# A change to a kernel

A Trainium2 kernel in raw Bass. Each change is traced through the code before it is run; then its result is given, and at the end why.

## The inputs

From the reference program:

~~~python
kernel_name = 'mk_vit_tower_d1_tok_img512_r4_a8257f'
~~~

The reference program's inputs, by name, type and shape:

~~~text
x: float32 [64, 3, 224, 224]
L0_tok_W: float32 [128, 2352]
L0_tok_b: float32 [128]
L0_tok_class_token: float32 [1, 128]
L0_tok_pos_embed: float32 [65, 128]
L0_attn_w_qkv: float32 [384, 128]
L0_attn_w_agg: float32 [128, 128]
L0_attn_b_agg: float32 [128]
L0_ffn_router_w: float32 [128, 4]
L0_ffn_router_b: float32 [4]
L0_ffn_enc_w1: float32 [4, 128, 256]
L0_ffn_enc_b1: float32 [4, 256]
L0_ffn_enc_w2: float32 [4, 256, 256]
L0_ffn_enc_b2: float32 [4, 256]
L0_ffn_enc_g: float32 [4, 256]
L0_ffn_enc_beta: float32 [4, 256]
L0_ffn_attn_in_w: float32 [4, 256, 768]
L0_ffn_attn_in_b: float32 [4, 768]
L0_ffn_attn_out_w: float32 [4, 256, 256]
L0_ffn_attn_out_b: float32 [4, 256]
L0_ffn_lstm_wi_f: float32 [4, 256, 1024]
L0_ffn_lstm_wh_f: float32 [4, 256, 1024]
L0_ffn_lstm_b_f: float32 [4, 1024]
L0_ffn_lstm_wi_b: float32 [4, 256, 1024]
L0_ffn_lstm_wh_b: float32 [4, 256, 1024]
L0_ffn_lstm_b_b: float32 [4, 1024]
L0_ffn_sig_w1: float32 [4, 512, 256]
L0_ffn_sig_b1: float32 [4, 256]
L0_ffn_sig_w2: float32 [4, 256, 256]
L0_ffn_sig_b2: float32 [4, 256]
L0_ffn_tan_w1: float32 [4, 512, 256]
L0_ffn_tan_b1: float32 [4, 256]
L0_ffn_tan_w2: float32 [4, 256, 256]
L0_ffn_tan_b2: float32 [4, 256]
L0_ffn_dec_w1: float32 [4, 256, 256]
L0_ffn_dec_b1: float32 [4, 256]
L0_ffn_dec_w2: float32 [4, 256, 128]
L0_ffn_dec_b2: float32 [4, 128]
L0_ffn_dec_g: float32 [4, 128]
L0_ffn_dec_beta: float32 [4, 128]
~~~

## The kernel

This version passes the check below. Parts that the changes do not touch are left out, as marked.

~~~python
from contextlib import ExitStack
import concourse.bass as bass
from concourse import mybir
F32 = mybir.dt.float32
F16 = mybir.dt.float16
I32 = mybir.dt.int32
ALU = mybir.AluOpType
ACT = mybir.ActivationFunctionType
AX = mybir.AxisListType
ds = bass.ds
P = 128
IMAGES, CHANNELS, GRID, PATCH = 64, 3, 8, 28
ROWS = CHANNELS * PATCH
SIDE = GRID * PATCH
SEQ = GRID * GRID + 1
TOKENS = IMAGES * SEQ
HID = 128
D = 256
KD = D // P
EXPERTS = 4
HEAD = 16
EPS = 1e-5
BASE = 4
SCALE = HEAD ** -0.5
GROUP = 4
UNIT = GROUP * SEQ
WIDE = 416
# ... lines 28 to 38 left out
    def sem(name):
        made.append(ctx.enter_context(nc.semaphore(tag + name)))
        return made[-1]
# ... lines 42 to 69 left out
def tokens_stage(nc, ps, io, h0, ident):
# ... lines 71 to 74 left out
    WHOLE = 21
# ... lines 76 to 79 left out
        sb = lambda name, shape: ctx.enter_context(nc.sbuf_tensor(name, shape, F32))
        sem, made = semaphores(nc, ctx)
# ... lines 82 to 87 left out
        bias = sb("tok_bias", [P, 1])
# ... lines 89 to 93 left out
        turned, kept, padded = sem("w_turned"), sem("w_kept"), sem("rows_padded")
        packed_act, packed_dve = sem("packed_by_act"), sem("packed_by_dve")
        summed, stored, cls_done = sem("tok_summed"), sem("tok_stored"), sem("cls_done")
# ... lines 97 to 211 left out
        sb = lambda name, shape: ctx.enter_context(nc.sbuf_tensor(tag + name, shape, F32))
        sem, made = semaphores(nc, ctx, tag)
        center = sb("center", [P, P])
        mean = sb("mean", [P, P])
        eps = sb("eps", [P, 1])
        xc = sb("xc", [P, 2, WIDE])
        sq = sb("sq", [P, 2, WIDE])
# ... lines 219 to 222 left out
        squared, varied, rooted = sem("squared"), sem("varied"), sem("rooted")
        inverted, normed, spilled = sem("inverted"), sem("normed"), sem("spilled")
# ... lines 225 to 297 left out
class Attention:
    UNITS = IMAGES // GROUP
    HALF = 4
    CLS = 32
    def __init__(self, nc, ctx, make_sem, tag, C, split=False):
        sb = lambda name, shape, dt=F32: ctx.enter_context(nc.sbuf_tensor(tag + name, shape, dt))
        self.split = split
        self.passes = PASSES if split else ((0, 0),)
        sem = lambda name: make_sem(tag + name)
# ... lines 307 to 336 left out
        self.after = [self.order[s * per:(s + 1) * per] for s in range(self.steps)]
# ... lines 338 to 389 left out
    def pe_piece(self, pe, ps, w_in, unit, par, idx):
        C = self.C
        kind, m = self.order[idx]
        bank = ps[:, 6 + idx % 2, :]
# ... lines 394 to 486 left out
        for odd in range(2):
# ... lines 488 to 502 left out
    def dve_run(self, dve, base, ps, src, extra=None):
# ... lines 504 to 548 left out
    def act_piece(self, act, ps, bias_q, factor, unit, par, idx):
        C = self.C
        kind, m = self.order[idx]
        act.wait_ge(self.piece_done, BASE + unit * self.pieces + idx + 1)
        bank = ps[:, 6 + idx % 2, :]
# ... lines 554 to 565 left out
    def act_run(self, act, base, ps, bias_q, bias_o, store_o, factor=1.0):
# ... lines 567 to 614 left out
        sb = lambda name, shape: ctx.enter_context(nc.sbuf_tensor(name, shape, F32))
        sem, made = semaphores(nc, ctx)
        att = Attention(nc, ctx, sem, "a1_", 1)
        rows = sb("a1_rows", [P, 4, HID])
        cols = sb("a1_cols", [P, 4, P])
        bias = sb("a1_bias", [P, 1])
        loaded, turned, kept = sem("a1_loaded"), sem("a1_w_turned"), sem("a1_w_kept")
# ... lines 622 to 654 left out
        sb = lambda name, shape: ctx.enter_context(nc.sbuf_tensor(name, shape, F32))
        ident = sb("ident", [P, P])
# ... lines 657 to 664 left out
NVEC = 16
def experts_stage(nc, ps, io, z2_dram, x_dram, peak_dram):
    with ExitStack() as ctx:
        sb = lambda name, shape: ctx.enter_context(nc.sbuf_tensor(name, shape, F32))
        sem, made = semaphores(nc, ctx)
        ident = sb("x_ident", [P, P])
# ... lines 671 to 675 left out
        vec = sb("x_vec", [P, NVEC])
# ... lines 677 to 682 left out
        w_in = ctx.enter_context(nc.sbuf_tensor("w_in", [P, KD, 2, 3 * D], F16))
# ... lines 684 to 690 left out
        factor = sb("x_factor", [P, 1])
# ... lines 692 to 695 left out
        b2c = sb("b2c", [P, KD])
        in_b = sb("in_b", [P, 3 * KD])
        out_b = sb("out_b", [P, KD])
        mean = sb("x_mean", [P, P])
        eps = sb("x_eps", [P, 1])
        h1 = sb("x_h1", [P, 2, KD, WIDE])
        hc = sb("x_hc", [P, RING, KD, WIDE])
        sq = sb("x_sq", [P, 2, KD, WIDE])
# ... lines 704 to 708 left out
        gained, measured, most_turned, most_shared, sizing, w_high, w_low = [
            sem("x_" + n) for n in ("gained", "measured", "most_turned", "most_shared", "sizing", "w_high", "w_low")]
        SIZING = 6
        consts, z_in, id_zero, id_done, ones = (sem("x_consts"), sem("x_z_in"), sem("x_id_zero"), sem("x_id_done"),
                                                sem("x_ones"))
# ... lines 714 to 717 left out
        squared, varied, rooted, inverted, h_ready = (sem("x_squared"), sem("x_varied"), sem("x_rooted"),
                                                      sem("x_inverted"), sem("x_h_ready"))
# ... lines 720 to 932 left out
def lstm_stage(nc, ps, io, x_dram, peak_dram, mem_dram):
    HALF = IMAGES
# ... lines 935 to 937 left out
    GROUPS = EXPERTS * 2
# ... lines 939 to 941 left out
    with ExitStack() as ctx:
        sb = lambda name, shape, dt=F32: ctx.enter_context(nc.sbuf_tensor(name, shape, dt))
        sem, made = semaphores(nc, ctx)
        ident = sb("l_ident", [P, P])
        ones = sb("l_ones", [3, P])
        peak = sb("l_peak", [P, EXPERTS, UNITS])
        w = sb("l_w", [P, EXPERTS, 2, 2 * KD, 2, G4], F16)
        bias = sb("l_bias", [P, EXPERTS, G4])
# ... lines 950 to 964 left out
        s1 = sb("l_s1", [P, 1])
        total = sb("l_total", [P, 1])
        scale = sb("l_scale", [P, GROUPS, 2])
# ... lines 968 to 973 left out
        measured, most_turned, most_shared, sizing, scaled, w_high, w_low = [
            sem("l_" + n) for n in ("measured", "most_turned", "most_shared", "sizing", "scaled", "w_high", "w_low")]
        summed, biased, gated, ig_done, fc_done, cell_done, squashed, h_done, turned, h_high, h_low = [
# ... lines 977 to 996 left out
        def _(sp):
# ... lines 998 to 1033 left out
        def _(pool):
# ... lines 1035 to 1044 left out
        def _(pe):
            def products(t, e, first):
# ... lines 1047 to 1052 left out
                for kk in range(last + 1):
                    if kk == KD:
                        pe.wait_ge(h_low, BASE + v - EXPERTS + 1)
                    for turn_, (a, b) in enumerate(PASSES):
                        for n in range(2):
                            for d in range(2):
                                lhsT = xs[:, PAR(t, first), a, d, e, kk, :] if kk < KD else hs[:, e, a, d, kk - KD, :]
                                mm = pe.matmul(ps[d * HALF:(d + 1) * HALF, 2 * z + n, :], lhsT,
# ... lines 1061 to 1063 left out
            def turn(t, e):
                v = t * EXPERTS + e
                for x in (e, e + 1):
                    pe.wait_ge(h_done, BASE + v + x - e + 1)
                    for k in range(KD):
                        mm = pe.transpose(ps[:, 6 + x % 2, k * P:(k + 1) * P], hid[:, x, k * P:(k + 1) * P], ident[:, :])
# ... lines 1070 to 1097 left out
        def _(dve):
# ... lines 1099 to 1110 left out
            for g in range(GROUPS):
                e, d = g // 2, g % 2
                rows = slice(d * HALF, (d + 1) * HALF)
# ... lines 1114 to 1144 left out
            def update(t, e, first, par, last):
# ... lines 1146 to 1171 left out
                dve.tensor_tensor(hid[:, e, :], gz[:, 2 * D:3 * D], tc[:, :], ALU.mult).then_inc(h_done, 1)
# ... lines 1173 to 1187 left out
        def _(act):
            def high_x(t, par, e):
                act.wait_ge(x_in, BASE + (t + 1) * 32)
                act.activation(xs[:, par, 0, :, e], x[:, :, e], ACT.Identity, scale=x_scale[:, e:e + 1]).then_inc(x_high, 1)
            def keep_h(v, e, t):
                act.wait_ge(turned, BASE + v + 1)
                if t is not None:
                    act.wait_ge(saved[e], BASE + t * 32)
                act.activation(hs[:, e, 0], now_h(e), ACT.Identity, scale=TOP).then_inc(h_high, 1)
            def squash(t, e, par, last):
                v, z = t * EXPERTS + e, e % 2
                act.wait_ge(biased, BASE + v + 1)
                act.activation(gates[:, z, 0:3 * D], gates[:, z, 0:3 * D], ACT.Sigmoid).then_inc(gated, 1)
                act.activation(gates[:, z, 3 * D:4 * D], gates[:, z, 3 * D:4 * D], ACT.Tanh).then_inc(gated, 1)
                act.wait_ge(cell_done, BASE + v + 1)
                act.wait_ge(h_done, BASE + v)
                act.activation(tc[:, :], cell[:, e, :], ACT.Tanh).then_inc(squashed, 1)
# ... lines 1205 to 1207 left out
            for q in range(MATRICES):
                e, d, j = q // 4, q // 2 % 2, q % 2
                act.wait_ge(sizing, BASE + SIZING * (q // 2 + 1))
                act.activation(stage[q % STAGES][:, :, :], stage[q % STAGES][:, :, :], ACT.Identity,
                               scale=scale[:, q // 2, j:j + 1]).then_inc(scaled, 1)
                act.wait_ge(scaled, BASE + q + 1)
                act.copy(w[:, e, d, KD * j:KD * (j + 1), 0, :], stage[q % STAGES][:, :, :]).then_inc(w_high, 1)
# ... lines 1215 to 1232 left out
            with act.Fori(0, TRIPS - 1) as i:
# ... lines 1234 to 1237 left out
HEAD_VECTORS = dict(sig_b1=(0, KD), sig_b2=(2, KD), tan_b1=(4, KD), tan_b2=(6, KD), dec_b1=(8, KD), dec_b2=(10, 1),
                    dec_g=(11, 1), dec_beta=(12, 1))
NHEAD = 13
def head_stage(nc, ps, io, h1_dram, z2_dram, mem_dram, out):
# ... lines 1242 to 1253 stand in the diff
            at += k * width
        raw = sb("h_raw", [P, 2, at])
        w = sb("h_w", [P, EXPERTS, 2, at], F16)
        OURS = PLACE["s2"][0]
        NW = len(PLACE)
# ... lines 1259 to 1267 left out
        factor = sb("h_factor", [P, EXPERTS, NW])
        bias1 = sb("h_bias1", [P, EXPERTS, 3, KD])
        d2_sum = sb("h_d2_sum", [P, KD])
        d2_mean = sb("h_d2_mean", [P, KD])
        vec_rows = sb("h_vec_rows", [EXPERTS * NHEAD, P])
# ... lines 1273 to 1280 stand in the diff
        rs1 = sb("h_rs1", [P, KD, W])
        rt1 = sb("h_rt1", [P, KD, W])
        rs1s, rt1s, ggs, rd1s = [sb(n, [P, 2, KD, W], F16) for n in ("h_rs1s", "h_rt1s", "h_ggs", "h_rd1s")]
        gs = sb("h_gs", [P, KD, W])
# ... lines 1285 to 1310 stand in the diff
                                    "w_low", "w_low2")]
        mem_in = [sem(f"h_mem_in{q}") for q in range(2)]
        out_done, vec_turned, vec_kept = sem("h_out_done"), sem("h_vec_turned"), sem("h_vec_kept")
        block = open_block(nc, ctx, made)
        E = EXPERTS
# ... lines 1316 to 1322 stand in the diff
            for name, (at, k) in HEAD_VECTORS.items():
                sp.dma_start(vec_rows[E * at:E * (at + k), :],
# ... lines 1325 to 1330 stand in the diff
                                 mem_dram[e, d][ds(c * TC, TC)].rearrange("t f q k b -> f t (q k b)")).then_inc(mem_in[e % 2], 16)
            NAMES = dict(s1="sig_w1", t1="tan_w1", d1="dec_w1", s2="sig_w2", t2="tan_w2", d2="dec_w2")
            for e in range(E):
# ... lines 1334 to 1336 left out
                for name, (at, k, width) in PLACE.items():
                    sp.dma_start(raw[:, e % 2, at:at + k * width].rearrange("p (k n) -> p k n", n=width),
                                 io[NAMES[name]][e].rearrange("(k p) n -> p k n", p=P)).then_inc(raw_in[e % 2], 16)
                if e == 1:
                    load_mem(0, 0)
                    load_mem(0, 1)
                    sp.dma_start(h1[:, :], z2_dram).then_inc(z2_in, 16)
            sp.wait_ge(z2_sorted, BASE + 1)
            sp.dma_start(h1[:, :], h1_dram).then_inc(h1_in, 16)
# ... lines 1346 to 1419 stand in the diff
            pe.wait_ge(vec_kept, BASE + len(HEAD_VECTORS))
            for e in range(E):
                at, _ = HEAD_VECTORS["dec_b2"]
                mm = pe.matmul(ps[:, 0, e:e + 1], mean[:, :], vec[:, e, at:at + 1], start=True, stop=True)
            mm.then_inc(prep_pe, 1)
            for e in range(E):
                pe.wait_ge(measured, BASE + e + 1)
# ... lines 1427 to 1433 stand in the diff
            pe.wait_ge(id_done, BASE + 1)
            def group(name, e, m, bank, moving):
                at, nk, width = PLACE[name]
                for k in range(nk):
                    for turn_, (a, b) in enumerate(PASSES):
                        here = at + k * width + m * P
                        mm = pe.matmul(ps[:, bank, 0:W], w[:, e, b, here:here + P], moving(k, a),
                                       start=(k == 0 and turn_ == 0), stop=(k == nk - 1 and turn_ == 2))
                mm.then_inc(S[name + "_done"], 1)
            part_of = lambda split: lambda k, a: split[:, a, k, :]
            def decode_first(p, e):
# ... lines 1445 to 1459 stand in the diff
                    q = e % 2
                    pe.wait_ge(mem_in[q], BASE + (c * 2 + e // 2 + 1) * 32)
                    mv = lambda k, a, q=q: mem[:, q, k // KD, :, a, k % KD, :]
# ... lines 1463 to 1524 stand in the diff
            for e in range(E):
                here = raw[:, e % 2]
                dve.wait_ge(raw_in[e % 2], BASE + (e // 2 + 1) * 16 * NW)
                at, k, width = PLACE["d2"]
                d2 = here[:, at:at + k * width].rearrange("p (k n) -> p k n", n=width)
                dve.tensor_reduce(d2_sum[:, :], d2, AX.X, ALU.add).then_inc(centred, 1)
                dve.wait_ge(centred, BASE + 3 * e + 1)
                dve.tensor_scalar(d2_mean[:, :], d2_sum[:, :], 1.0 / P, None, ALU.mult).then_inc(centred, 1)
                dve.wait_ge(centred, BASE + 3 * e + 2)
                dve.tensor_tensor(d2, d2, d2_mean[:, :].unsqueeze(2).broadcast_to([P, k, width]), ALU.subtract).then_inc(centred, 1)
# ... lines 1535 to 1559 left out
                then(dve.scalar_tensor_tensor(out=factor[:, e, 0:3], in0=power[:, 0:3], scalar=1.0 / TOP,
                                              in1=inv_power[:, NW:NW + 3], op0=ALU.mult, op1=ALU.mult), after=False)
                then(dve.scalar_tensor_tensor(out=factor[:, e, 3:NW], in0=power[:, 3:NW], scalar=1.0 / TOP / TOP,
                                              in1=SECOND(power), op0=ALU.mult, op1=ALU.mult))
                for n, name in enumerate(HIDDEN):
                    at, k = HEAD_VECTORS[name]
                    then(dve.tensor_scalar(bias1[:, e, n, :], vec[:, e, at:at + k], r_scale[:, n:n + 1], None, ALU.mult), after=False)
# ... lines 1567 to 1569 left out
            low_w(E - 1)
            def high(name, n, scaled, split, readers):
# ... lines 1572 to 1614 stand in the diff
                dve.scalar_tensor_tensor(out=gg[:, :, :], in0=gs[:, :, :], scalar=TOP, in1=gt[:, :, :],
                                         op0=ALU.mult, op1=ALU.mult).then_inc(S["gated"], 1)
# ... lines 1617 to 1664 stand in the diff
            def leave(n, e, name, banks, dst, bias, func):
                for m, bank in banks:
                    act.wait_ge(S[name + "_done"], BASE + n * KD + m + 1)
                    at = order.index(name)
                    act.activation(dst[:, m, :], ps[:, bank, 0:W], func, bias=bias(m),
                                   scale=factor[:, e, at:at + 1]).then_inc(S[name + "_kept"], 1)
            def hidden(n, e, name, banks, dst):
                act.wait_ge(S[name + "_split"], BASE + n)
                leave(n, e, name, banks, dst, lambda m: bias1[:, e, order.index(name), m:m + 1], ACT.Relu)
# ... lines 1674 to 1706 stand in the diff
                    if not (first and e == 0):
                        hidden(n - 1, (e - 1) % E, "d1", ((0, 6), (1, 7)), rd1)
# ... lines 1709 to 1717 stand in the diff
                for n, (at, k, width) in enumerate(PLACE.values()):
                    act.wait_ge(sizing, BASE + SIZING * (e + 1))
                    act.activation(raw[:, e % 2, at:at + k * width], raw[:, e % 2, at:at + k * width], ACT.Identity,
# ... lines 1721 to 1737 stand in the diff
    experts = {name[len("L0_ffn_"):]: ap for name, ap in inputs.items() if name.startswith("L0_ffn_")}
    scratch = lambda name, *shape: nc.dram_tensor(name, shape, F32).ap()
    h1 = scratch("h1_scratch", P, TOKENS)
    z2 = scratch("z2_scratch", P, TOKENS)
    x = scratch("x_scratch", EXPERTS, SEQ, P, KD, IMAGES)
    peak = scratch("peak_scratch", P, EXPERTS * IMAGES // GROUP)
    mem = nc.dram_tensor("mem_scratch", (EXPERTS, 2, SEQ, P, 2, KD, IMAGES), F16).ap()
    with nc.psum_tensor("banks", [P, 8, 512], F32) as ps:
        stages(nc, ps, first, experts, inputs, h1, z2, x, peak, mem, out)
def stages(nc, ps, first, experts, inputs, h1, z2, x, peak, mem, out):
# ... lines 1748 to 1773 left out
~~~

## The check

Each version is built for the chip and then run in the instruction-level simulator with its race detector on. The run must end, and the outputs must be finite and agree with the reference within bounds. A version can fail by a data race, a semaphore race, a deadlock, NaN or inf, wrong values, a read of memory that it has not written, or a refusal by the build. The simulator fills memory that was never written with NaN and refuses most reads of bytes that still belong to an earlier tile.

## Change 1, to the kernel above

~~~diff
--- before.py
+++ after.py
@@ -1242,12 +1242,14 @@
     TC = 5
     W = TC * IMAGES
     CHUNKS = SEQ // TC
+    BLOCKS = -(-W // P)
+    WT = BLOCKS * P
     with ExitStack() as ctx:
         sb = lambda name, shape, dt=F32: ctx.enter_context(nc.sbuf_tensor(name, shape, dt))
         sem, made = semaphores(nc, ctx)
         ident = sb("h_ident", [P, P])
         h1 = sb("h_h1", [P, TOKENS])
-        z2s = sb("h_z2s", [P, SEQ, IMAGES])
+        z2s = sb("h_z2s", [P, SEQ + 1, IMAGES])
         PLACE, at = {}, 0
         for name, k, width in (("s1", 2 * KD, D), ("t1", 2 * KD, D), ("d1", KD, D), ("s2", KD, D), ("t2", KD, D), ("d2", KD, P)):
             PLACE[name] = (at, k, width)
@@ -1273,8 +1275,9 @@
         vec = sb("h_vec", [P, EXPERTS, NHEAD])
         b2c = sb("h_b2c", [P, EXPERTS])
         rw = sb("h_rw", [P, EXPERTS])
-        rwb = sb("h_rwb", [P, EXPERTS, P])
         rb = sb("h_rb", [P, EXPERTS])
+        gain = sb("h_gain", [P, EXPERTS, P])
+        beta = sb("h_beta", [P, EXPERTS, P])
         mean = sb("h_mean", [P, P])
         eps = sb("h_eps", [P, 1])
         mem = sb("h_mem", [P, 2, 2, TC, 2, KD, IMAGES], F16)
@@ -1285,26 +1288,30 @@
         gt = sb("h_gt", [P, KD, W])
         gg = sb("h_gg", [P, KD, W])
         rd1 = sb("h_rd1", [P, KD, W])
-        dc = sb("h_dc", [P, EXPERTS, W])
-        sq = sb("h_sq", [P, W])
-        var = sb("h_var", [P, EXPERTS, W])
-        y = sb("h_y", [P, EXPERTS, W])
-        PAIRS_OUT = -(-TC // 2)
-        acc = sb("h_acc", [P, PAIRS_OUT * P])
-        logit = sb("h_logit", [P, EXPERTS, W])
-        lg = sb("h_lg", [P, EXPERTS, W])
-        lmax = sb("h_lmax", [P, W])
-        lsum = sb("h_lsum", [P, W])
-        linv = sb("h_linv", [P, W])
-        rows = sb("h_rows", [P, PAIRS_OUT, P])
+        dc = sb("h_dc", [P, WT])
+        residual = sb("h_residual", [P, WT])
+        sq = sb("h_sq", [P, BLOCKS, P])
+        squares = sb("h_squares", [P, BLOCKS, EXPERTS])
+        deviation = sb("h_deviation", [P, BLOCKS, EXPERTS])
+        inverse = sb("h_inverse", [P, BLOCKS, EXPERTS])
+        share = sb("h_share", [P, BLOCKS, EXPERTS])
+        weight = sb("h_weight", [P, BLOCKS, EXPERTS])
+        dcg = sb("h_dcg", [P, EXPERTS, BLOCKS, P])
+        acc = sb("h_acc", [P, BLOCKS, P])
+        logit = sb("h_logit", [P, CHUNKS * BLOCKS, EXPERTS])
+        shares = sb("h_shares", [P, CHUNKS * BLOCKS, EXPERTS])
+        lmax = sb("h_lmax", [P, CHUNKS * BLOCKS])
+        lsum = sb("h_lsum", [P, CHUNKS * BLOCKS])
+        linv = sb("h_linv", [P, CHUNKS * BLOCKS])
+        rows = sb("h_rows", [P, BLOCKS, P])
         names = ("s1_done s1_kept t1_done t1_kept s2_done s2_kept t2_done t2_kept d1_done d1_kept d2_done d2_kept "
-                 "squared var_done var_kept gated logits logits_kept paired lmaxed lshifted lexped lsummed linverted "
-                 "s1_high t1_high d1_high g_high s1_split t1_split d1_split g_split "
-                 "rooted inverted normed scaled stepped divided mixed turned rows_kept")
+                 "gated s1_high t1_high d1_high g_high s1_split t1_split d1_split g_split "
+                 "dc_turned residual squared summed gained rooted inverted shared weighed stepped h1_turned rows_kept")
         S = {n: sem("h_" + n) for n in names.split()}
         v_in, z2_in, h1_in, id_zero, id_done, ones, prep, prep_pe = [
             sem("h_" + n) for n in ("v_in", "z2_in", "h1_in", "id_zero", "id_done", "ones", "prep", "prep_pe")]
-        z2_sorted = sem("h_z2_sorted")
+        z2_sorted, dc_zeroed, routed, softened = [
+            sem("h_" + n) for n in ("z2_sorted", "dc_zeroed", "routed", "softened")]
         raw_in = [sem(f"h_raw_in{q}") for q in range(2)]
         centred, measured, most_turned, most_shared, sizing, w_scaled, w_high, w_low, w_low2 = [
             sem("h_" + n) for n in ("centred", "measured", "most_turned", "most_shared", "sizing", "w_scaled", "w_high",
@@ -1316,7 +1323,7 @@
         HIDDEN = ("sig_b1", "tan_b1", "dec_b1")
         SECOND = lambda a: a[:, NW:NW + 3]
         SIZING = 13
-        tiles = lambda a: a.rearrange("p (t b) -> p t b", b=IMAGES)
+        LOADED = len(HEAD_VECTORS) + 2 + 2 * E
         major = lambda a: a.rearrange("p (b s) -> p s b", s=SEQ)
         @block.sync
         def _(sp):
@@ -1325,6 +1332,9 @@
                              io[name].rearrange("e (k p) -> (e k) p", p=P)).then_inc(v_in, 16)
             sp.dma_start(rw[:, :], io["router_w"]).then_inc(v_in, 16)
             sp.dma_start(rb[:, :], io["router_b"].partition_broadcast(P)).then_inc(v_in, 16)
+            for e in range(E):
+                sp.dma_start(gain[:, e, :], io["dec_g"][e].partition_broadcast(P)).then_inc(v_in, 16)
+                sp.dma_start(beta[:, e, :], io["dec_beta"][e].partition_broadcast(P)).then_inc(v_in, 16)
             def load_mem(c, e):
                 for d in range(2):
                     sp.dma_start(mem[:, e % 2, d].rearrange("p t q k b -> p t (q k b)"),
@@ -1346,74 +1356,65 @@
             for e in range(2, E):
                 sp.wait_ge(S["t1_done"], BASE + (e - 1) * KD)
                 load_mem(0, e)
+            def rows_out(c):
+                sp.wait_ge(S["rows_kept"], BASE + c + 1)
+                here = out[:, ds(c * TC, TC), :]
+                for odd in range(2):
+                    sp.dma_start(here[:, odd:TC:2, :],
+                                 rows[odd * IMAGES:(odd + 1) * IMAGES, 0:(TC + 1 - odd) // 2, :]).then_inc(out_done, 16)
             with sp.Fori(0, CHUNKS - 1) as i:
                 for e in range(E):
                     sp.wait_ge(S["t1_done"], BASE + ((i + 1) * E + e - 1) * KD)
                     load_mem(i + 1, e)
+                rows_out(i)
+            rows_out(CHUNKS - 1)
+            sp.wait_ge(out_done, BASE + CHUNKS * 32)
         @block.gpsimd
         def _(pool):
             make_identity(pool, ident, id_zero, id_done)
             pool.memset(mean[:, :], 1.0 / P).then_inc(ones, 1)
             pool.memset(eps[:, :], EPS).then_inc(ones, 1)
             pool.memset(units[:, :], 1.0).then_inc(ones, 1)
-            pool.memset(acc[:, :], 0.0).then_inc(ones, 1)
-            pool.wait_ge(ones, BASE + 4)
+            pool.memset(dc[:, W:WT], 0.0).then_inc(ones, 1)
+            pool.memset(z2s[:, SEQ, :], 0.0).then_inc(ones, 1)
+            pool.memset(residual[:, W:WT], 0.0).then_inc(ones, 1)
+            pool.wait_ge(ones, BASE + 6)
             pool.wait_ge(id_done, BASE + 1)
             for e in range(E):
                 if e == 2:
                     pool.wait_ge(z2_in, BASE + 16)
-                    pool.tensor_copy(z2s[:, :, :], major(h1[:, :])).then_inc(z2_sorted, 1)
+                    pool.tensor_copy(z2s[:, 0:SEQ, :], major(h1[:, :])).then_inc(z2_sorted, 1)
                 pool.wait_ge(w_high, BASE + e + 1)
                 pool.tensor_tensor(w[:, e, 1, 0:OURS], raw[:, e % 2, 0:OURS], w[:, e, 0, 0:OURS], ALU.subtract).then_inc(w_low, 1)
             def low(name, n, scaled, split):
                 pool.wait_ge(S[name + "_high"], BASE + n + 1)
                 pool.tensor_tensor(split[:, 1], scaled[:, :, :], split[:, 0], ALU.subtract).then_inc(S[name + "_split"], 1)
-            def mix(c, e):
-                n = c * (E - 1) + e
-                if e == 1:
-                    pool.wait_ge(S["turned"], BASE + c)
-                else:
-                    pool.wait_ge(S["stepped"], BASE + n - 1)
-                pool.wait_ge(S["scaled"], BASE + c * E + e + 1)
-                pool.tensor_tensor(acc[:, 0:W], y[:, 0, :] if e == 1 else acc[:, 0:W], y[:, e, :],
-                                   ALU.add).then_inc(S["stepped"], 1)
-            def finish(c):
-                pool.wait_ge(S["stepped"], BASE + (c + 1) * (E - 1))
-                pool.wait_ge(S["linverted"], BASE + c + 1)
-                pool.tensor_tensor(acc[:, 0:W], acc[:, 0:W], linv[:, :], ALU.mult).then_inc(S["divided"], 1)
-                pool.wait_ge(S["divided"], BASE + c + 1)
-                pool.tensor_tensor(tiles(acc[:, 0:W]), tiles(acc[:, 0:W]), major(h1[:, :])[:, ds(c * TC, TC), :],
-                                   ALU.add).then_inc(S["mixed"], 1)
-            def chunk(c, first):
-                for e in range(E):
-                    n = c * E + e
-                    prev = not (first and e == 0)
-                    if prev:
-                        low("g", n - 1, gg, ggs)
-                    if not first and e == 3:
-                        mix(c - 1, 1)
-                    low("s1", n, rs1, rs1s)
-                    if prev:
-                        low("d1", n - 1, rd1, rd1s)
-                    if not first and e == 3:
-                        mix(c - 1, 2)
-                    low("t1", n, rt1, rt1s)
-                if not first:
-                    mix(c - 1, 3)
-                    finish(c - 1)
-            chunk(0, True)
+            def take_residual(c):
+                pool.wait_ge(S["h1_turned"], BASE + c)
+                pool.tensor_copy(residual[:, 0:W].rearrange("p (t b) -> p t b", b=IMAGES),
+                                 major(h1[:, :])[:, ds(c * TC, TC), :]).then_inc(S["residual"], 1)
+            def round_(n, prev):
+                if prev:
+                    low("g", n - 1, gg, ggs)
+                low("s1", n, rs1, rs1s)
+                if prev:
+                    low("d1", n - 1, rd1, rd1s)
+                low("t1", n, rt1, rt1s)
+            for e in range(E):
+                round_(e, e > 0)
             pool.wait_ge(h1_in, BASE + 16)
             with pool.Fori(0, CHUNKS - 1) as i:
-                chunk(i + 1, False)
+                for e in range(E):
+                    round_((i + 1) * E + e, True)
+                    if e == 0:
+                        take_residual(i)
             low("g", CHUNKS * E - 1, gg, ggs)
+            take_residual(CHUNKS - 1)
             low("d1", CHUNKS * E - 1, rd1, rd1s)
-            for e in range(1, E):
-                mix(CHUNKS - 1, e)
-            finish(CHUNKS - 1)
         @block.tensor
         def _(pe):
-            pe.wait_ge(ones, BASE + 3)
-            pe.wait_ge(v_in, BASE + 16 * (len(HEAD_VECTORS) + 2))
+            pe.wait_ge(ones, BASE + 6)
+            pe.wait_ge(v_in, BASE + 16 * LOADED)
             pe.wait_ge(id_done, BASE + 1)
             pe.transpose(ps[:, 1, 0:E * NHEAD], vec_rows[:, :],
                          ident[0:E * NHEAD, 0:E * NHEAD]).then_inc(vec_turned, 1)
@@ -1427,7 +1428,15 @@
                 pe.transpose(ps[0:NW + 3, 2, 0:P], most[:, e, :], ident[:, :]).then_inc(most_turned, 1)
                 pe.wait_ge(sizing, BASE + SIZING * e + 2)
                 pe.matmul(ps[:, 3, 0:NW + 3], units[:, :], diag[:, :], start=True, stop=True).then_inc(most_shared, 1)
-            pe.wait_ge(prep, BASE + 2)
+            pe.wait_ge(prep, BASE + 1)
+            pe.wait_ge(z2_sorted, BASE + 1)
+            tokens = z2s[:, :, :].rearrange("p s b -> p (s b)")
+            for c in range(CHUNKS):
+                for j in range(BLOCKS):
+                    at = c * W + j * P
+                    mm = pe.matmul(ps[:, 5, (c * BLOCKS + j) * E:(c * BLOCKS + j + 1) * E], tokens[:, at:at + P], rw[:, :],
+                                   start=True, stop=True)
+            mm.then_inc(routed, 1)
             pe.wait_ge(sizing, BASE + SIZING * E)
             pe.wait_ge(w_low, BASE + E)
             pe.wait_ge(w_low2, BASE + E)
@@ -1445,15 +1454,22 @@
                 pe.wait_ge(S["g_split"], BASE + p + 1)
                 pe.wait_ge(S["d2_kept"], BASE + p)
                 group("d1", e, 0, 6, part_of(ggs))
-                pe.wait_ge(S["var_kept"], BASE + p)
+                pe.wait_ge(S["gained"], BASE + p)
                 group("d1", e, 1, 7, part_of(ggs))
             def decode_second(p, e):
                 pe.wait_ge(S["d1_split"], BASE + p + 1)
                 group("d2", e, 0, 6, part_of(rd1s))
-            def variances(p):
-                pe.wait_ge(S["squared"], BASE + p + 1)
-                pe.matmul(ps[:, 7, 0:W], mean[:, :], sq[:, :], start=True, stop=True).then_inc(S["var_done"], 1)
-            def chunk(c, first, second=False):
+            def turn_decoded(p):
+                pe.wait_ge(S["d2_kept"], BASE + p + 1)
+                for j in range(BLOCKS):
+                    mm = pe.transpose(ps[:, 7, j * P:(j + 1) * P], dc[:, j * P:(j + 1) * P], ident[:, :])
+                mm.then_inc(S["dc_turned"], 1)
+            def turn_residual(c):
+                pe.wait_ge(S["residual"], BASE + c + 1)
+                for j in range(BLOCKS):
+                    mm = pe.transpose(ps[:, 3, j * P:(j + 1) * P], residual[:, j * P:(j + 1) * P], ident[:, :])
+                mm.then_inc(S["h1_turned"], 1)
+            def chunk(c, first):
                 for e in range(E):
                     n = c * E + e
                     prev, before = not (first and e == 0), (e - 1) % E
@@ -1463,62 +1479,49 @@
                     for m in range(KD):
                         pe.wait_ge(S["t2_kept"], BASE + n * KD - 1 + m)
                         group("s1", e, m, m, mv)
-                    if e == 0 and not first and not second:
-                        turn_out(c - 2)
-                    pe.wait_ge(S["logits_kept"], BASE + n)
+                    if e == 3 and not first:
+                        turn_residual(c - 1)
                     group("t1", e, 0, 2, mv)
                     if prev:
                         decode_first(n - 1, before)
-                    if e == 0:
-                        pe.wait_ge(S["rows_kept"], BASE + c - 1)
                     pe.wait_ge(S["t1_kept"], BASE + n * KD)
+                    if e == 3:
+                        pe.wait_ge(S["rows_kept"], BASE + c)
                     group("t1", e, 1, 3, mv)
                     pe.wait_ge(S["s1_split"], BASE + n + 1)
                     pe.wait_ge(S["s2_kept"], BASE + n * KD)
+                    if first and e == 0:
+                        pe.wait_ge(softened, BASE + 1)
                     for m in range(KD):
                         group("s2", e, m, 4 + m, part_of(rs1s))
                     if prev:
                         decode_second(n - 1, before)
-                    if first and e == 0:
-                        pe.wait_ge(z2_sorted, BASE + 1)
-                    pe.wait_ge(S["t1_kept"], BASE + n * KD + 1)
-                    pe.matmul(ps[:, 2, 0:W], rwb[:, e, :], z2s[:, ds(c * TC, TC), :],
-                              start=True, stop=True).then_inc(S["logits"], 1)
                     pe.wait_ge(S["t1_split"], BASE + n + 1)
                     for m in range(KD):
                         group("t2", e, m, m, part_of(rt1s))
                     if prev:
-                        variances(n - 1)
-            def turn_out(c):
-                pe.wait_ge(S["mixed"], BASE + c + 1)
-                for j in range(PAIRS_OUT):
-                    mm = pe.transpose(ps[:, 3, j * P:(j + 1) * P], acc[:, j * P:(j + 1) * P], ident[:, :])
-                mm.then_inc(S["turned"], 1)
+                        turn_decoded(n - 1)
             chunk(0, True)
-            chunk(1, False, True)
-            with pe.Fori(0, CHUNKS - 2) as i:
-                chunk(i + 2, False)
+            with pe.Fori(0, CHUNKS - 1) as i:
+                chunk(i + 1, False)
             LAST = CHUNKS * E - 1
-            turn_out(CHUNKS - 2)
+            turn_residual(CHUNKS - 1)
             decode_first(LAST, E - 1)
             decode_second(LAST, E - 1)
-            variances(LAST)
-            pe.wait_ge(S["rows_kept"], BASE + CHUNKS - 1)
-            turn_out(CHUNKS - 1)
+            turn_decoded(LAST)
         @block.vector
         def _(dve):
             dve.wait_ge(vec_turned, BASE + 1)
             for at, k in HEAD_VECTORS.values():
                 dve.tensor_copy(vec[:, :, at:at + k],
                                 ps[:, 1, E * at:E * (at + k)].rearrange("p (e k) -> p e k", k=k)).then_inc(vec_kept, 1)
-            dve.wait_ge(v_in, BASE + 16 * (len(HEAD_VECTORS) + 2))
-            dve.tensor_copy(rwb[:, :, :], rw[:, :].unsqueeze(2).broadcast_to([P, E, P])).then_inc(prep, 1)
+            dve.wait_ge(v_in, BASE + 16 * LOADED)
             dve.wait_ge(prep_pe, BASE + 1)
             at, _ = HEAD_VECTORS["dec_b2"]
             dve.tensor_tensor(b2c[:, :], vec[:, :, at], ps[:, 0, 0:E], ALU.subtract).then_inc(prep, 1)
             dve.wait_ge(vec_kept, BASE + len(HEAD_VECTORS))
             dve.wait_ge(id_done, BASE + 1)
-            dve.wait_ge(ones, BASE + 4)
+            dve.wait_ge(ones, BASE + 6)
             def low_w(e):
                 dve.wait_ge(w_high, BASE + e + 1)
                 dve.tensor_tensor(w[:, e, 1, OURS:], raw[:, e % 2, OURS:], w[:, e, 0, OURS:], ALU.subtract).then_inc(w_low2, 1)
@@ -1572,43 +1575,36 @@
                 dve.wait_ge(S[name + "_kept"], BASE + (n + 1) * KD)
                 dve.wait_ge(S[readers], BASE + n * (KD if readers != "d2_done" else 1))
                 dve.tensor_copy(split[:, 0], scaled[:, :, :]).then_inc(S[name + "_high"], 1)
-            all_ = lambda a: a[:, :].unsqueeze(1).broadcast_to([P, E, W])
-            def shift_logits(c):
-                dve.wait_ge(S["logits_kept"], BASE + (c + 1) * E)
-                dve.tensor_tensor(lg[:, 0:2, :], logit[:, 0:2, :], logit[:, 2:4, :], ALU.max).then_inc(S["paired"], 1)
-                dve.wait_ge(S["paired"], BASE + 2 * c + 1)
-                dve.tensor_tensor(lmax[:, :], lg[:, 0, :], lg[:, 1, :], ALU.max).then_inc(S["lmaxed"], 1)
-                dve.wait_ge(S["lmaxed"], BASE + c + 1)
-                dve.tensor_tensor(lg[:, :, :], logit[:, :, :], all_(lmax), ALU.subtract).then_inc(S["lshifted"], 1)
-            def sum_up(c):
-                dve.wait_ge(S["lexped"], BASE + c + 1)
-                dve.tensor_tensor(lsum[:, :], lg[:, 0, :], lg[:, 1, :], ALU.add)
-                dve.tensor_tensor(lmax[:, :], lg[:, 2, :], lg[:, 3, :], ALU.add).then_inc(S["paired"], 1)
-                dve.wait_ge(S["paired"], BASE + 2 * c + 2)
-                dve.tensor_tensor(lsum[:, :], lsum[:, :], lmax[:, :], ALU.add).then_inc(S["lsummed"], 1)
-            def invert_sum(c):
-                dve.wait_ge(S["lsummed"], BASE + c + 1)
-                dve.wait_ge(S["mixed"], BASE + c)
-                dve.reciprocal(linv[:, :], lsum[:, :]).then_inc(S["linverted"], 1)
-            def scale(c, e):
-                n = c * E + e
-                dve.wait_ge(S["rooted"], BASE + c + 1)
-                dve.reciprocal(var[:, e, :], var[:, e, :]).then_inc(S["inverted"], 1)
-                dve.wait_ge(S["inverted"], BASE + n + 1)
-                dve.wait_ge(S["mixed"], BASE + c)
-                at, _ = HEAD_VECTORS["dec_g"]
-                dve.scalar_tensor_tensor(out=y[:, e, :], in0=dc[:, e, :], scalar=vec[:, e, at:at + 1],
-                                         in1=var[:, e, :], op0=ALU.mult, op1=ALU.mult).then_inc(S["normed"], 1)
-                dve.wait_ge(S["normed"], BASE + n + 1)
-                dve.scalar_tensor_tensor(out=y[:, e, :], in0=y[:, e, :], scalar=vec[:, e, at + 1:at + 2],
-                                         in1=lg[:, e, :], op0=ALU.add, op1=ALU.mult).then_inc(S["scaled"], 1)
+            def soften():
+                count = CHUNKS * BLOCKS
+                wide = lambda a: a[:, :].unsqueeze(2).broadcast_to([P, count, E])
+                dve.wait_ge(routed, BASE + 1)
+                dve.tensor_tensor(logit[:, :, :], ps[:, 5, 0:count * E].rearrange("p (n e) -> p n e", e=E),
+                                  rb[:, :].unsqueeze(1).broadcast_to([P, count, E]), ALU.add).then_inc(softened, 1)
+                dve.wait_ge(softened, BASE + 1)
+                dve.tensor_reduce(lmax[:, :], logit[:, :, :], AX.X, ALU.max).then_inc(softened, 1)
+                dve.wait_ge(softened, BASE + 2)
+                dve.tensor_tensor(shares[:, :, :], logit[:, :, :], wide(lmax), ALU.subtract).then_inc(softened, 1)
+                dve.wait_ge(softened, BASE + 4)
+                dve.tensor_reduce(lsum[:, :], shares[:, :, :], AX.X, ALU.add).then_inc(softened, 1)
+                dve.wait_ge(softened, BASE + 5)
+                dve.reciprocal(linv[:, :], lsum[:, :]).then_inc(softened, 1)
+                dve.wait_ge(softened, BASE + 6)
+                dve.tensor_tensor(shares[:, :, :], shares[:, :, :], wide(linv), ALU.mult).then_inc(softened, 1)
+                dve.wait_ge(softened, BASE + 7)
+            soften()
             def keep_d2(p, e):
                 dve.wait_ge(S["d2_done"], BASE + p + 1)
-                dve.tensor_scalar(dc[:, e, :], ps[:, 6, 0:W], factor[:, e, 5:6], b2c[:, e:e + 1],
+                dve.wait_ge(S["dc_turned"], BASE + p)
+                dve.tensor_scalar(dc[:, 0:W], ps[:, 6, 0:W], factor[:, e, 5:6], b2c[:, e:e + 1],
                                   ALU.mult, ALU.add).then_inc(S["d2_kept"], 1)
-            def keep_var(p, e):
-                dve.wait_ge(S["var_done"], BASE + p + 1)
-                dve.tensor_copy(var[:, e, :], ps[:, 7, 0:W]).then_inc(S["var_kept"], 1)
+            def keep_gained(p, e):
+                dve.wait_ge(S["squared"], BASE + p + 1)
+                dve.tensor_tensor(dcg[:, e], ps[:, 7, 0:WT].rearrange("p (j f) -> p j f", f=P),
+                                  gain[:, e, :].unsqueeze(1).broadcast_to([P, BLOCKS, P]), ALU.mult).then_inc(S["gained"], 1)
+            def sum_squares(p, e):
+                dve.wait_ge(S["squared"], BASE + p + 1)
+                dve.tensor_reduce(squares[:, :, e], sq[:, :, :], AX.X, ALU.add).then_inc(S["summed"], 1)
             def gate(n):
                 dve.wait_ge(S["t2_kept"], BASE + (n + 1) * KD)
                 dve.wait_ge(S["g_split"], BASE + n)
@@ -1617,48 +1613,79 @@
                 dve.wait_ge(S["gated"], BASE + n + 1)
                 dve.wait_ge(S["d1_done"], BASE + n * KD)
                 dve.tensor_copy(ggs[:, 0], gg[:, :, :]).then_inc(S["g_high"], 1)
+            def add_betas(c):
+                dve.tensor_copy(share[:, :, :], shares[:, ds(c * BLOCKS, BLOCKS), :]).then_inc(S["shared"], 1)
+                dve.wait_ge(S["shared"], BASE + c + 1)
+                for e in range(E):
+                    for j in range(BLOCKS):
+                        if e == 0:
+                            op = dve.tensor_scalar(acc[:, j, :], beta[:, e, :], share[:, j, e:e + 1], None, ALU.mult)
+                        else:
+                            op = dve.scalar_tensor_tensor(out=acc[:, j, :], in0=beta[:, e, :], scalar=share[:, j, e:e + 1],
+                                                          in1=acc[:, j, :], op0=ALU.mult, op1=ALU.add)
+                    op.then_inc(S["stepped"], 1)
+                    dve.wait_ge(S["stepped"], BASE + c * 2 * E + e + 1)
+            def weigh(c):
+                dve.wait_ge(S["rooted"], BASE + c + 1)
+                dve.reciprocal(inverse[:, :, :], deviation[:, :, :]).then_inc(S["inverted"], 1)
+                dve.wait_ge(S["inverted"], BASE + c + 1)
+                dve.tensor_tensor(weight[:, :, :], inverse[:, :, :], share[:, :, :], ALU.mult).then_inc(S["weighed"], 1)
+                dve.wait_ge(S["weighed"], BASE + c + 1)
+            def add_decoded(c, e):
+                for j in range(BLOCKS):
+                    op = dve.scalar_tensor_tensor(out=acc[:, j, :], in0=dcg[:, e, j, :], scalar=weight[:, j, e:e + 1],
+                                                  in1=acc[:, j, :], op0=ALU.mult, op1=ALU.add)
+                op.then_inc(S["stepped"], 1)
+                dve.wait_ge(S["stepped"], BASE + c * 2 * E + E + e + 1)
+            def finish(c):
+                dve.wait_ge(S["h1_turned"], BASE + c + 1)
+                dve.wait_ge(out_done, BASE + c * 32)
+                dve.tensor_tensor(rows[:, :, :], acc[:, :, :], ps[:, 3, 0:WT].rearrange("p (j f) -> p j f", f=P),
+                                  ALU.add).then_inc(S["rows_kept"], 1)
             def chunk(c, first):
                 for e in range(E):
                     n = c * E + e
                     prev, before = not (first and e == 0), (e - 1) % E
+                    two = not first or e >= 2
                     if prev:
                         gate(n - 1)
-                    if not first or e >= 2:
-                        keep_var(n - 2, (e - 2) % E)
-                    if not first and e == 0:
-                        shift_logits(c - 1)
-                    if not first and e == 3:
-                        scale(c - 1, 2)
+                    if two:
+                        keep_gained(n - 2, (e - 2) % E)
+                        sum_squares(n - 2, (e - 2) % E)
                     high("s1", n, rs1, rs1s, "s2_done")
+                    if not first:
+                        if e == 0:
+                            add_betas(c - 1)
+                        elif e == 1:
+                            weigh(c - 1)
+                            add_decoded(c - 1, 0)
+                            add_decoded(c - 1, 1)
+                        elif e == 2:
+                            add_decoded(c - 1, 2)
+                            add_decoded(c - 1, 3)
+                        else:
+                            finish(c - 1)
                     if prev:
                         high("d1", n - 1, rd1, rd1s, "d2_done")
-                    if not first:
-                        if e == 0:
-                            sum_up(c - 1)
-                        else:
-                            scale(c - 1, (0, 0, 1, 3)[e])
                     high("t1", n, rt1, rt1s, "t2_done")
                     if prev:
                         keep_d2(n - 1, before)
-                    dve.wait_ge(S["logits"], BASE + n + 1)
-                    dve.tensor_scalar(logit[:, e, :], ps[:, 2, 0:W], rb[:, e:e + 1], None,
-                                      ALU.add).then_inc(S["logits_kept"], 1)
-                    if not first and e == 0:
-                        invert_sum(c - 1)
             chunk(0, True)
             with dve.Fori(0, CHUNKS - 1) as i:
                 chunk(i + 1, False)
             LAST = CHUNKS * E - 1
             gate(LAST)
-            keep_var(LAST - 1, E - 2)
-            shift_logits(CHUNKS - 1)
+            keep_gained(LAST - 1, E - 2)
+            sum_squares(LAST - 1, E - 2)
+            add_betas(CHUNKS - 1)
             high("d1", LAST, rd1, rd1s, "d2_done")
-            sum_up(CHUNKS - 1)
             keep_d2(LAST, E - 1)
-            keep_var(LAST, E - 1)
-            invert_sum(CHUNKS - 1)
+            keep_gained(LAST, E - 1)
+            sum_squares(LAST, E - 1)
+            weigh(CHUNKS - 1)
             for e in range(E):
-                scale(CHUNKS - 1, e)
+                add_decoded(CHUNKS - 1, e)
+            finish(CHUNKS - 1)
         @block.scalar
         def _(act):
             order = list(PLACE)
@@ -1674,33 +1701,20 @@
             def column(e, name):
                 at, _ = HEAD_VECTORS[name]
                 return lambda m: vec[:, e, at + m:at + m + 1]
-            def exponentials(c):
-                act.wait_ge(S["lshifted"], BASE + c + 1)
-                act.activation(lg[:, :, :], lg[:, :, :], ACT.Exp).then_inc(S["lexped"], 1)
-            def square(p, e):
-                act.wait_ge(S["d2_kept"], BASE + p + 1)
-                act.wait_ge(S["var_done"], BASE + p)
-                act.activation(sq[:, :], dc[:, e, :], ACT.Square).then_inc(S["squared"], 1)
+            def square(p):
+                act.wait_ge(S["dc_turned"], BASE + p + 1)
+                act.wait_ge(S["summed"], BASE + p)
+                act.activation(sq[:, :, :], ps[:, 7, 0:WT].rearrange("p (j f) -> p j f", f=P),
+                               ACT.Square).then_inc(S["squared"], 1)
             def roots(c):
-                act.wait_ge(S["var_kept"], BASE + (c + 1) * E)
-                act.activation(var[:, :, :], var[:, :, :], ACT.Sqrt, bias=eps[:, 0:1]).then_inc(S["rooted"], 1)
-            def rows_out(c):
-                act.wait_ge(S["turned"], BASE + c + 1)
-                act.wait_ge(out_done, BASE + c * 32)
-                act.copy(rows[:, :, :], ps[:, 3, 0:PAIRS_OUT * P].rearrange("p (j f) -> p j f", f=P)).then_inc(S["rows_kept"], 1)
-                act.wait_ge(S["rows_kept"], BASE + c + 1)
-                here = out[:, ds(c * TC, TC), :]
-                for odd in range(2):
-                    act.dma_start(here[:, odd:TC:2, :],
-                                  rows[odd * IMAGES:(odd + 1) * IMAGES, 0:(TC + 1 - odd) // 2, :]).then_inc(out_done, 16)
-            def chunk(c, first, second=False):
+                act.wait_ge(S["summed"], BASE + (c + 1) * E)
+                act.wait_ge(S["inverted"], BASE + c)
+                act.activation(deviation[:, :, :], squares[:, :, :], ACT.Sqrt, bias=eps[:, 0:1],
+                               scale=1.0 / P).then_inc(S["rooted"], 1)
+            def chunk(c, first):
                 for e in range(E):
                     n = c * E + e
                     hidden(n, e, "s1", ((0, 0), (1, 1)), rs1)
-                    if not first and e == 0:
-                        if not second:
-                            rows_out(c - 2)
-                        exponentials(c - 1)
                     if not first and e == 1:
                         roots(c - 1)
                     hidden(n, e, "t1", ((0, 2),), rt1)
@@ -1709,9 +1723,9 @@
                     hidden(n, e, "t1", ((1, 3),), rt1)
                     act.wait_ge(S["gated"], BASE + n)
                     leave(n, e, "s2", ((0, 4), (1, 5)), gs, column(e, "sig_b2"), ACT.Sigmoid)
+                    leave(n, e, "t2", ((0, 0), (1, 1)), gt, column(e, "tan_b2"), ACT.Tanh)
                     if not (first and e == 0):
-                        square(n - 1, (e - 1) % E)
-                    leave(n, e, "t2", ((0, 0), (1, 1)), gt, column(e, "tan_b2"), ACT.Tanh)
+                        square(n - 1)
             act.wait_ge(ones, BASE + 2)
             act.wait_ge(vec_kept, BASE + len(HEAD_VECTORS))
             for e in range(E):
@@ -1721,17 +1735,15 @@
                                    scale=w_scale[:, e, n:n + 1]).then_inc(w_scaled, 1)
                 act.wait_ge(w_scaled, BASE + NW * (e + 1))
                 act.copy(w[:, e, 0, :], raw[:, e % 2, :]).then_inc(w_high, 1)
+            act.wait_ge(softened, BASE + 3)
+            act.activation(shares[:, :, :], shares[:, :, :], ACT.Exp).then_inc(softened, 1)
             chunk(0, True)
-            chunk(1, False, True)
-            with act.Fori(0, CHUNKS - 2) as i:
-                chunk(i + 2, False)
-            rows_out(CHUNKS - 2)
-            hidden(CHUNKS * E - 1, E - 1, "d1", ((0, 6), (1, 7)), rd1)
-            exponentials(CHUNKS - 1)
-            square(CHUNKS * E - 1, E - 1)
+            with act.Fori(0, CHUNKS - 1) as i:
+                chunk(i + 1, False)
+            LAST = CHUNKS * E - 1
+            hidden(LAST, E - 1, "d1", ((0, 6), (1, 7)), rd1)
+            square(LAST)
             roots(CHUNKS - 1)
-            rows_out(CHUNKS - 1)
-            act.wait_ge(out_done, BASE + CHUNKS * 32)
 def vit_tower(nc, inputs, out):
     first = dict(x="x", tok_W="L0_tok_W", tok_b="L0_tok_b", cls="L0_tok_class_token", pos="L0_tok_pos_embed",
                  w_qkv="L0_attn_w_qkv", w_agg="L0_attn_w_agg", b_agg="L0_attn_b_agg")
~~~

### Trace

1. Hunks in order.
- Shapes: BLOCKS = -(-320 // 128) = 3, WT = 384; `z2s` grows to 66 rows of 64.
- Buffers: `rwb`, `var`, `y`, `lg` go; `gain`, `beta`, `residual`, `squares`, `deviation`, `inverse`, `share(s)`, `weight`, `dcg` arrive; `dc`, `sq`, `acc`, `logit`, `lmax/lsum/linv` are reshaped.
- Semaphores: a new `names` list, plus `dc_zeroed`, `routed`, `softened`; `LOADED` = 8 + 2 + 8 = 18.
- SP: eight more `v_in` DMAs; the output DMAs move here from ACT.
- Pool: three pad memsets (`ones` reaches 6); `take_residual` replaces `mix`/`finish`.
- PE: routing into bank 5 once; `turn_decoded` into bank 7; `turn_residual` into bank 3; variance and per-round logit matmuls go.
- DVE: `soften`, `keep_gained`, `sum_squares`, `add_betas`, `weigh`, `add_decoded`, `finish`.
- ACT: `square` reads bank 7, `roots` reads `squares`, one global Exp; `rows_out` goes.

2. Space. Removed per partition: 2048 + 5·5120 + 1280 + 1536 + 3840 + 1536 = 35840 B. Added: 4096 + 5·1536 + 240 + 6144 + 1248 + 468 + 256 = 20132 B. The stage shrinks. `S` falls from 41 semaphores to 33, plus three. `dc_zeroed` is never waited on, so it blocks nothing.

3. Setup counts. SP issues 8 vector DMAs, `rw`, `rb` and 2·4 rows of gain and beta: 18·16, as `16 * LOADED` asks. `io["dec_g"][e]` holds 128 values (k = 1 in HEAD_VECTORS), so a broadcast to [128, 128] fits. `prep` now has one increment (b2c) and PE asks for `BASE + 1`. Pool makes six `ones` increments, and PE and DVE wait for 6. ACT still waits for 2 before `eps`; its first use is in `roots`, behind `summed` from DVE, which has waited for 6.

4. Routing. `at` runs to 12·320 + 256 = 4096, and 4096 + 128 = 4224 = 66·64, exactly the extended `z2s`. Row 65 comes from `pool.memset(z2s[:, SEQ, :], 0.0)`, closed by `ones` 6; rows 0 to 64 by `z2_sorted`. The output is 39·4 = 156 columns of bank 5. Every matmul has start=True and nothing accumulates, so clearing the bank's bits loses no data, by the PSUM rules in the Trainium skill. Operands are [128 K, 128 tokens] and [128 K, 4], giving [token, expert].

5. Can PE stall at `pe.wait_ge(z2_sorted, BASE + 1)`? Pool reaches the sort at e == 2 after `w_high` 2; that needs the sizing of experts 0 and 1, whose PE transposes come in the loop before this wait. SP issues the z2 DMA at e == 1. SP's waits at 1334-1336 are left out; PE's loop has already finished all four experts by then. No cycle shows.

6. `soften`: DVE increments to 1, 2, 3; ACT waits for 3 and its Exp makes 4; DVE waits for 4 and makes 5, 6, 7. Each value has one possible origin. Does s2 overwrite bank 5 before DVE reads it? The logit add makes `softened` 1, and PE waits for that before the first s2 group. `softened` needs `low_w(3)`, whose `w_high` 4 ACT has issued before its own wait, so no cycle.

7. `dc` is now single. `keep_d2(p)` waits for `dc_turned` ≥ p, so the transposes of p-1 have read it. PE waits for `d2_kept` p+1. Columns 320 to 383 are zeroed by Pool and never rewritten.

8. Bank 7, p = 5 as a middle case. d1 m=1 writes it after `gained` 5. ACT reads it; d1_kept leads to d1_high, d1_split, d2 and `d2_kept` 6, then the transposes write it. `square(5)` waits for `dc_turned` 6; `keep_gained(5)` waits for `squared` 6; d1 m=1 of p = 6 waits for `gained` 6. Every pair of engines on the bank is ordered.

9. Bank 3. At e == 3 of chunk c, `turn_residual(c-1)` follows t2 of e == 2, which waited for t1_split and hence t1_kept of that round. DVE's `finish(c-1)` waits for `h1_turned` c. PE then waits for `rows_kept` c before t1 m=1. Bank 2 lost its `logits_kept` wait: its only remaining reader in the rounds is ACT's t1, covered by the same t1_split. Does the `rows_kept` wait deadlock? DVE reaches `finish` after `high("s1", n)`, whose s1 groups PE has already issued, and `out_done` needs only earlier chunks. It does not.

10. Round order. DVE round n runs gate(n-1), keep_gained(n-2), high s1. `keep_gained(n-2)` needs `square(n-2)`, at the end of ACT's round n-1, behind `dc_turned` n-1 at the end of PE's round n-1. In the first chunk, n = 2 has keep_gained(0) and PE asks `gained` 1. In the tail, decode_first(51) asks 51 and keep_gained(50) stands before high d1 51. Both meet.

11. `roots(c-1)` at ACT's e == 1 asks `summed` 4c: the sum for p = 4c-1 is in DVE's round 4c+1, before high s1 and before `weigh`. ACT's s1 leave precedes `roots`, so DVE passes high s1, and `rooted` arrives. `squares` column 0 is overwritten at e == 2, after `weigh` waited for `rooted`. `deviation` is guarded by `inverted`; `sq` by `summed`.

12. `dcg`: slices 0 and 1 are read at e == 1, rewritten at e == 2 and 3; slices 2 and 3 are read at e == 2, rewritten in the next chunk. For the same-engine read after write, which the Trainium skill's Vector page calls unsafe without a semaphore: slice 3 written at e == 1 is followed by waits on `rooted`, `inverted`, `weighed` and `stepped` before e == 2's use. In the tail, slice 3 precedes `summed`, which ACT's `roots` answers before `weigh`; DVE is strict FIFO, so the write is finished.

13. `stepped`: 4 from betas and 4 from decoded per chunk. Waits are 8c + e + 1 and 8c + 4 + e + 1; the last is 104. `acc[:, j]` is first written by the e == 0 `tensor_scalar`, so the removed memset is not missed. `share` is copied at e == 0 and read by `weigh` at e == 1; the next copy comes a chunk later, behind DVE's own wait on `weighed`.

14. Residual: Pool waits for `h1_turned` c, so the earlier transpose has read it; `h1_in` is waited before the loop. PE's tail `turn_residual(12)` needs take_residual(12), after low g 51, which DVE's gate(51) feeds.

15. Output: token t·64 + b lies in block t // 2, partition (t % 2)·64 + b. Even rows take blocks 0:3, odd rows 0:2, as the DMAs slice. SP's `rows_out(i)` waits for chunk i+1's e == 3, whose mem loads SP has already issued. `out_done` ends at 416 = 13·32; `finish(c)` waits for 32c, with no later DMA in flight.

16. Values: (dc·gain)·inverse·share + beta·share + h1 is the old formula; `scale=1.0 / P` with eps bias gives sqrt(mean square + eps). Pad rows are zero, finite and never sent. Operands: `keep_gained` and `finish` have one PSUM input each, Pool touches only SBUF, pointer scalars are fp32.

17. One residue: buffer `residual` and semaphore `residual` both carry the string "h_residual". They are different kinds of object; nothing printed makes that a refusal.

18. Weighing: no fault was found. The riskiest new access is the triple use of bank 7, closed by `pe.wait_ge(S["gained"], BASE + p)` together with DVE's wait on `squared`. A pass is forecast.

Verdict before the run: it passes the check (chance of passing: 86 in 100).

### Result

The version passed the check. It also gave the right result on a Trainium2 chip.

## Why change 1 passed

A near version failed with a data race:

~~~text
PsumBankConflict: PSUM bank conflict (core 0): Activation READ(banks) and the earlier DVE READ(banks) both use PSUM bank 7, partitions 0-31, and nothing orders them: the earlier instruction is DVE instruction #5124 and engine Activation is only synchronized with DVE instructions through #5123.
Prior Instruction I-9920 : DVE TensorTensor wait:S[h_dc_turned]>=5 out=[dt.float32@h_dcg_set:[[1536, 128], [1, 384]]] in=[dt.float32@banks_set+3584:[[4096, 128], [1, 384]], dt.float32@h_gain_set:[[512, 128], [0, 3], [1, 128]]] op=AluOpType.mult  update:S[h_gained]++1
[cut]
~~~

From that version to this one:

~~~diff
--- before.py
+++ after.py
@@ -1455,5 +1455,4 @@
                 pe.wait_ge(S["d2_kept"], BASE + p)
                 group("d1", e, 0, 6, part_of(ggs))
-                pe.wait_ge(S["squared"], BASE + p)
                 pe.wait_ge(S["gained"], BASE + p)
                 group("d1", e, 1, 7, part_of(ggs))
@@ -1601,5 +1600,5 @@
                                   ALU.mult, ALU.add).then_inc(S["d2_kept"], 1)
             def keep_gained(p, e):
-                dve.wait_ge(S["dc_turned"], BASE + p + 1)
+                dve.wait_ge(S["squared"], BASE + p + 1)
                 dve.tensor_tensor(dcg[:, e], ps[:, 7, 0:WT].rearrange("p (j f) -> p j f", f=P),
                                   gain[:, e, :].unsqueeze(1).broadcast_to([P, BLOCKS, P]), ALU.mult).then_inc(S["gained"], 1)
@@ -1649,9 +1648,8 @@
                     prev, before = not (first and e == 0), (e - 1) % E
                     two = not first or e >= 2
-                    if two:
-                        keep_gained(n - 2, (e - 2) % E)
                     if prev:
                         gate(n - 1)
                     if two:
+                        keep_gained(n - 2, (e - 2) % E)
                         sum_squares(n - 2, (e - 2) % E)
                     high("s1", n, rs1, rs1s, "s2_done")
@@ -1677,6 +1675,6 @@
                 chunk(i + 1, False)
             LAST = CHUNKS * E - 1
+            gate(LAST)
             keep_gained(LAST - 1, E - 2)
-            gate(LAST)
             sum_squares(LAST - 1, E - 2)
             add_betas(CHUNKS - 1)
~~~

It holds. The tightest place is PSUM bank 7: the turned decode output is read by ACT in `square` and by DVE in `keep_gained`. Two engines on one bank and quadrant conflict even when both only read; the Trainium skill's PSUM page says so, and the checker's message enforces it. `dve.wait_ge(S["squared"], BASE + p + 1)` in `keep_gained` puts DVE's read after ACT's, and PE's `pe.wait_ge(S["gained"], BASE + p)` puts the next write of bank 7 after both.

The near version's `keep_gained` waited only for `dc_turned`, the same semaphore that releases ACT. Its run names `DVE TensorTensor wait:S[h_dc_turned]>=5`, a multiply into `h_dcg` from `banks_set+3584`; with BASE = 4 this is `keep_gained` at p = 0. The other party, `Activation READ(banks)`, is likely `square`, whose id is not in the printed message. PE's extra `squared` wait in that version guarded only PE's write, not the two reads. Once `gained` implies `squared`, that wait is redundant, so dropping it is safe.

The trace in hindsight. The forecast was right. Step 8 decided it: `square(5)` waits for `dc_turned` 6, `keep_gained(5)` for `squared` 6, and d1 m=1 of p = 6 for `gained` 6, which is the order the near version lacked. Step 16 has a false detail: "Pad rows are zero". The pads of `dc` and `residual` are zero, but `add_betas` adds beta·share there, and for every chunk but the last the third block's upper half routes real tokens of the next chunk. Those rows are finite and not sent. The doubt in step 17 over the shared string "h_residual" is settled: the build took it. Step 5 rested partly on left-out lines, which the run did not contradict.

To carry over. When two engines read the same PSUM bank and quadrant after one producer, check that one reader is ordered after the other's completion, not only after the producer's semaphore, and that the next writer is ordered after the last reader.
